# A change to a kernel

A Trainium2 kernel in Tile. Each change is traced through the code before it is run; then its result is given, and at the end why.

## The inputs

From the reference program:

~~~python
kernel_name = 'mk_adaln_d1_jaxref_r4_6d898b'
~~~

The reference program's inputs, by name, type and shape:

~~~text
L0_attn_x: float32 [2, 2048, 256]
L0_attn_qkv_w: float32 [768, 256]
L0_attn_qkv_b: float32 [768]
L0_attn_proj_w: float32 [256, 256]
L0_attn_proj_b: float32 [256]
L0_ffn_gate_w: float32 [8, 256]
L0_ffn_gate_b: float32 [8]
L0_ffn_expert_bias: float32 [8]
L0_ffn_w1: float32 [8, 256, 1024]
L0_ffn_b1: float32 [8, 1024]
L0_ffn_w2: float32 [8, 1024, 256]
L0_ffn_b2: float32 [8, 256]
L0_c: float32 [2, 256]
L0_wmod: float32 [256, 1536]
~~~

## The kernel

This version passes the check below.

~~~python
from contextlib import ExitStack
import numpy as np
import concourse.bass as bass
import concourse.tile as tile
from concourse import mybir
from concourse.bass import ds, ts
from concourse.masks import make_identity
from concourse._compat import with_exitstack
F32 = mybir.dt.float32
F32R = mybir.dt.float32r
I32 = mybir.dt.int32
AF = mybir.ActivationFunctionType
ALU = mybir.AluOpType
AX = mybir.AxisListType
NOSYNC = mybir.DependencyInfo(mybir.DependencyClass.NoSync, mybir.DependencyReason.DATA)
PSUM = bass.MemoryType.PSUM
DRAM = bass.MemoryType.DRAM
P = 128
B, N, C = 2, 2048, 256
H, D = 16, 16
NC2 = C // P
QB = 512
NQB = N // QB
TB = QB // P
NKT = N // P
NG = 4
KD = D + 1
KS = 3 * D
E, FF = 8, 1024
NF = FF // P
NTOK = B * N
NTT = NTOK // P
NEARLY = NTOK - 2 * QB
SOME = NEARLY // P - E + 1
SOME_PAIRS = -(-(SOME - E) // 2)
PAIRS = -(-(NTT - SOME - E) // 2)
SINGLES = NTT + E - 1 - SOME - 2 * PAIRS
W1ROW = NC2 * FF + NF
W2ROW = NF * C + C
NOBODY = 2.0 * NTOK
EPS = 1e-5
SCALE = D**-0.5
LEAD = 20
@with_exitstack
def adaln_block_kernel(ctx: ExitStack, tc: tile.TileContext, d: dict, out: bass.AP):
    nc = tc.nc
    def dram(shape, name):
        return dpool.tile(shape, F32, tag=name, name=name)
    dpool = ctx.enter_context(tc.tile_pool(name="scratch", bufs=1, space=DRAM))
    kd = [dram([H, 2, D // 2, 2, N], f"kd{b}") for b in range(B)]
    qd = [dram([H, 2, D // 2, 2, N], f"qd{b}") for b in range(B)]
    vd = [dram([NG, P, NKT, 4 * KD], f"vd{b}") for b in range(B)]
    hx = [dram([n, 2 * C], f"hx{n}") for n in (NEARLY, NTOK)]
    perm = dram([E * NTOK, 1], "perm")
    const = ctx.enter_context(tc.tile_pool(name="const", bufs=1))
    def ctile(shape, name, dtype=F32, pool=const):
        return pool.tile(shape, dtype, tag=name, name=name)
    cT = ctile([P, NC2, B], "cT")
    nc.sync.dma_start(out=cT, in_=d["cT"])
    ident = ctile([P, P], "ident")
    make_identity(nc, ident)
    mhalf = ctile([P, TB], "mhalf")
    nc.gpsimd.memset(mhalf, -0.5)
    xsrc = d["x"].rearrange("(i t p) c -> i p t c", t=TB, p=P)
    mods = ctile([P, 2, NC2, B], "mods")
    sb_row = [ctile([P, C], f"sb{b}") for b in range(B)]
    cb_row = [ctile([P, C], f"cb{b}") for b in range(B)]
    gapb = [ctile([P, C], f"gapb{b}") for b in range(B)]
    gb0 = ctile([P, C], "gb0")
    gbd = ctile([P, C], "gbd")
    cum = ctile([P, E], "cum")
    nc.gpsimd.memset(cum, 0.0)
    gw = ctile([P, NC2, E], "gw")
    gbias = ctile([P, 2, E], "gbias")
    ebase = ctile([P, E], "ebase")
    tri = ctile([P, P], "tri")
    ones = ctile([P, P], "ones")
    nc.gpsimd.memset(ones, 1.0)
    tokid = ctile([P, NTT], "tokid")
    rev = ctile([P, E], "rev")
    ap_ = ctx.enter_context(tc.tile_pool(name="attn_w", bufs=1))
    wk1 = ctx.enter_context(tc.tile_pool(name="work1", bufs=1))
    wk2 = ctx.enter_context(tc.tile_pool(name="work2", bufs=2))
    wk3 = ctx.enter_context(tc.tile_pool(name="work3", bufs=3))
    wk4 = ctx.enter_context(tc.tile_pool(name="work4", bufs=4))
    ptp = ctx.enter_context(tc.tile_pool(name="pt", bufs=8))
    ps_s = ctx.enter_context(tc.tile_pool(name="ps_s", bufs=3, space=PSUM))
    ps_m = ctx.enter_context(tc.tile_pool(name="ps_m", bufs=3, space=PSUM))
    ps_av = ctx.enter_context(tc.tile_pool(name="ps_av", bufs=1, space=PSUM))
    ps_w = ctx.enter_context(tc.tile_pool(name="ps_w", bufs=1, space=PSUM))
    prep = ExitStack()
    pr1 = prep.enter_context(tc.tile_pool(name="prep1", bufs=1))
    pr2 = prep.enter_context(tc.tile_pool(name="prep2", bufs=2))
    pr4 = prep.enter_context(tc.tile_pool(name="prep4", bufs=4))
    def atile(shape, name, dtype=F32):
        return ap_.tile(shape, dtype, tag=name, name=name)
    start_turn = [0]
    starting = [True]
    def wtile(name, shape=(P, QB)):
        if starting[0]:
            start_turn[0] += 1
            pool, tag = ((ps_w, "w"), (ps_s, "s"), (ps_m, "m"))[start_turn[0] % 3]
        else:
            pool, tag = ps_w, "w"
        return pool.tile(list(shape), F32, tag=tag, name=name)
    av = ps_av.tile([P, QB], F32, tag="av", name="av")
    nc.vector.memset(av, 0.0)
    def ptile(shape, name):
        return pr1.tile(shape, F32, tag=name, name=name)
    wqk = ptile([P, NC2, 4, P], "wqk")
    bqk = ptile([P, 4], "bqk")
    wv = ptile([P, NC2, C], "wv")
    vtmp = ptile([P, NG, TB, 4, KD], "vtmp")
    pwg = [atile([P, NC2, C], f"pwg{b}") for b in range(B)]
    kst = [atile([P, 2, N], f"kst{i}", F32R) for i in range(2)]
    vst = [atile([P, NKT, 4, KD], f"vst{i}") for i in range(2)]
    qst = [atile([P, 2, 2, QB], f"qst{i}", F32R) for i in range(3)]
    nmx = atile([P, P], "nmx")
    for i in range(3):
        if i < 2:
            (nc.gpsimd if i else nc.vector).memset(kst[i].bitcast(F32), 1.0)
        nc.gpsimd.memset(qst[i].bitcast(F32), 0.0)
    nc.gpsimd.memset(vtmp[:, :, :, :, D:KD].rearrange("p g t j o -> p (g t) (j o)"), 1.0)
    nc.gpsimd.memset(nmx, 0.0)
    wcol = wk1.tile([P, NC2, 2 * C], F32, tag="T", name="wcol")
    wsrc = d["wmod"].rearrange("(k p) m -> p k m", p=P)
    nc.scalar.dma_start(out=wcol, in_=wsrc[:, :, 0 : 2 * C])
    xin, css = {}, {}
    def load_x(i, key):
        xin[key] = wk3.tile([P, TB, C], F32, tag="x", name="x")
        nc.sync.dma_start(out=xin[key], in_=xsrc[i])
    def load_cs(blk):
        css[blk] = pr2.tile([P, 2, QB], F32, tag="cs", name="cs")
        nc.sync.dma_start(out=css[blk], in_=d["cs"][:, :, ts(blk, QB)])
    load_x(0, ("x", 0))
    nc.scalar.dma_start(out=wqk, in_=d["wqk"])
    nc.scalar.dma_start(out=bqk, in_=d["bqk"])
    load_cs(0)
    load_x(1, ("x", 1))
    nc.scalar.dma_start(out=wv, in_=d["wv"])
    load_cs(1)
    load_x(2, ("x", 2))
    load_x(3, ("x", 3))
    sc = ctile([P, NC2, B], "sc")
    nc.scalar.activation(sc, cT, AF.Exp, scale=-1.0)
    nc.vector.tensor_scalar_add(sc, sc, 1.0)
    nc.vector.reciprocal(sc, sc)
    nc.vector.tensor_mul(sc, cT, sc)
    pm = wtile("pm", (P, 2, NC2, B))
    for i in range(2):
        for ch in range(NC2):
            for k in range(NC2):
                nc.tensor.matmul(
                    pm[:, i, ch, :], wcol[:, k, ds(i * C + ch * P, P)], sc[:, k, :],
                    start=(k == 0), stop=(k == NC2 - 1),
                )
    nc.vector.tensor_copy(mods[:, 0], pm[:, 0])
    nc.vector.tensor_scalar_add(mods[:, 1], pm[:, 1], 1.0)
    def mod_rows():
        wrow = wk1.tile([P, NC2, 4 * C], F32, tag="dd", name="wrow")
        nc.sync.dma_start(out=wrow, in_=wsrc[:, :, 2 * C :])
        pw = wk1.tile([P, NC2, C], F32, tag="ot", name="pw")
        nc.sync.dma_start(out=pw, in_=d["pw"])
        pb = ptile([P, C], "pb")
        nc.sync.dma_start(out=pb, in_=d["pb"].partition_broadcast(P))
        vbT = ptile([P, NC2], "vbT")
        nc.sync.dma_start(out=vbT, in_=d["vbT"])
        scb = wk1.tile([P, NC2, B, P], F32, tag="T", name="scb")
        nc.gpsimd.tensor_copy(scb, sc.unsqueeze(3).to_broadcast([P, NC2, B, P]))
        vbb = ptile([P, NC2, P], "vbb")
        nc.gpsimd.tensor_copy(vbb, vbT.unsqueeze(2).to_broadcast([P, NC2, P]))
        for dst, name in ((gw, "gw"), (tri, "tri"), (tokid, "tokid")):
            nc.sync.dma_start(out=dst, in_=d[name])
        for dst, name in ((ebase, "ebase"), (rev, "rev")):
            nc.sync.dma_start(out=dst, in_=d[name].partition_broadcast(P))
        nc.sync.dma_start(out=gbias[:, 0, :], in_=d["gate_b"].partition_broadcast(P))
        nc.sync.dma_start(out=gbias[:, 1, :], in_=d["expert_bias"].partition_broadcast(P))
        yield
        for b in range(B):
            for kind in range(4):
                pg = wtile("pg", (P, C))
                for k in range(NC2):
                    nc.tensor.matmul(
                        pg, scb[:, k, b, :], wrow[:, k, ts(kind, C)],
                        start=(k == 0), stop=(k == NC2 - 1),
                    )
                if kind in (0, 3):
                    g = ptile([P, C], "g") if kind == 0 else (gb0, gbd)[b]
                    sgn = ptile([P, C], "sgn")
                    mag = ptile([P, C], "mag")
                    nc.vector.tensor_copy(g, pg)
                    nc.vector.tensor_scalar(sgn, g, 0.0, 2.0, ALU.is_ge, ALU.mult)
                    nc.vector.tensor_scalar_add(sgn, sgn, -1.0)
                    nc.vector.tensor_scalar(mag, g, -1.0, None, ALU.mult)
                    nc.vector.tensor_tensor(mag, mag, g, ALU.max)
                    nc.vector.tensor_scalar(mag, mag, 0.25, None, ALU.max)
                    nc.vector.tensor_mul(g, sgn, mag)
                    if kind == 0:
                        nc.gpsimd.tensor_tensor(
                            pwg[b], pw, g.unsqueeze(1).to_broadcast([P, NC2, C]), ALU.mult
                        )
                        nc.gpsimd.tensor_tensor(gapb[b], pb, g, ALU.mult)
                        yield
                        pv = wtile("pv", (P, C))
                        for k in range(NC2):
                            nc.tensor.matmul(
                                pv, vbb[:, k, :], pwg[b][:, k, :],
                                start=(k == 0), stop=(k == NC2 - 1),
                            )
                        nc.vector.tensor_tensor(gapb[b], gapb[b], pv, ALU.add)
                elif kind == 1:
                    nc.vector.tensor_copy(sb_row[b], pg)
                else:
                    nc.vector.tensor_scalar_add(cb_row[b], pg, 1.0)
                yield
        nc.gpsimd.tensor_tensor(gbd, gbd, gb0, ALU.subtract)
        nobody = ptile([P, E * NTT], "sgn")
        nc.gpsimd.memset(nobody, NOBODY)
        nc.sync.dma_start(out=perm.rearrange("(p r) o -> p (r o)", p=P), in_=nobody)
    scattered = {}
    def scatter(key, **args):
        one = nc.gpsimd.indirect_dma_start(**args).ins
        for other in scattered.setdefault(key, []):
            tc.declare_no_dep(one, other, reason="different rows")
        scattered[key].append(one)
    def stats(src):
        st = wk2.tile([P, TB, 6], F32, tag="st", name="st")
        mv = wk2.tile([P, TB, 2], F32, tag="mv", name="mv")
        rstd = wk2.tile([P, TB], F32, tag="rstd", name="rstd")
        shift = wk2.tile([P, TB], F32, tag="shift", name="shift")
        for t in range(TB):
            nc.vector.bn_stats(st[:, t, :], src(t))
            nc.vector.bn_aggr(mv[:, t, :], st[:, t, :])
            yield
        nc.gpsimd.tensor_scalar(rstd, mv[:, :, 1], EPS, None, ALU.add)
        nc.gpsimd.tensor_tensor(rstd, rstd, mhalf, ALU.pow)
        nc.vector.scalar_tensor_tensor(
            shift, mv[:, :, 0], -1.0, rstd, ALU.mult, ALU.mult
        )
        yield
        return shift, rstd
    def hat(eng, dst, src, shift, rstd, t):
        if eng is nc.scalar:
            eng.activation(
                dst, src, AF.Identity, bias=shift[:, t : t + 1], scale=rstd[:, t : t + 1]
            )
        else:
            eng.tensor_scalar(
                dst, src, rstd[:, t : t + 1], shift[:, t : t + 1], ALU.mult, ALU.add
            )
    def layernorm1(b, key, h, engines):
        x = xin.pop(key)
        shift, rstd = yield from stats(lambda t: x[:, t, :])
        for t in range(TB):
            hat(engines[t], x[:, t, :], x[:, t, :], shift, rstd, t)
            if t % 2:
                yield
        yield
        for ch in range(NC2):
            p = wtile("ln_t")
            for t in range(TB):
                nc.tensor.transpose(p[:, ts(t, P)], x[:, t, ts(ch, P)], ident)
            nc.scalar.activation(
                h[:, ch, :], p, AF.Identity,
                bias=mods[:, 0, ch, b : b + 1], scale=mods[:, 1, ch, b : b + 1],
            )
            yield
    def rope(h, kind, blk, dst):
        cs = css[blk]
        parts = []
        for eo in range(2):
            p = wtile("qk")
            for k in range(NC2):
                nc.tensor.matmul(
                    p, wqk[:, k, 2 * kind + eo, :], h[:, k, :],
                    start=(k == 0), stop=(k == NC2 - 1),
                )
            t = pr2.tile([P, 2, QB], F32, tag=f"t{eo}", name="t")
            for trig in range(2):
                nc.vector.scalar_tensor_tensor(
                    t[:, trig, :], p, bqk[:, 2 * kind + eo : 2 * kind + eo + 1], cs[:, trig, :],
                    ALU.add, ALU.mult,
                )
            parts.append(t)
            yield
        r, o = parts
        nc.gpsimd.tensor_tensor(r[:, 0, :], r[:, 0, :], o[:, 1, :], ALU.subtract)
        nc.gpsimd.tensor_tensor(r[:, 1, :], r[:, 1, :], o[:, 0, :], ALU.add)
        yield
        hi = pr2.tile([P, 2, QB], F32R, tag="hi", name="hi")
        nc.scalar.copy(hi, r)
        yield
        nc.gpsimd.tensor_tensor(r, r, hi.bitcast(F32), ALU.subtract)
        for l, part in enumerate((hi.bitcast(F32), r)):
            nc.sync.dma_start(out=dst[:, l, :, :, ts(blk, QB)], in_=part)
            yield
    def values(b, h, blk):
        for half in range(2):
            p = wtile("v", (P, 2, C))
            for t in range(2):
                for k in range(NC2):
                    nc.tensor.matmul(
                        p[:, t, :], h[:, k, ts(2 * half + t, P)], wv[:, k, :],
                        start=(k == 0), stop=(k == NC2 - 1),
                    )
            for t in range(2):
                nc.scalar.copy(
                    vtmp[:, :, 2 * half + t, :, 0:D],
                    p[:, t, :].rearrange("p (g j d) -> p g j d", g=NG, j=4),
                )
            yield
        nc.sync.dma_start(
            out=vd[b][:, :, ts(blk, TB), :].rearrange("g p t c -> p g (t c)"),
            in_=vtmp.rearrange("p g t j d -> p g (t j d)"),
        )
        yield
    def load_k(b, g, cols=slice(0, N)):
        k = kst[(b * NG + g) % 2]
        for j in range(2):
            s = kd[b].rearrange("h l d e n -> h l (d e) n")[4 * g + j : 4 * g + 4 : 2, :, :, cols]
            for i, l in enumerate((0, 0, 1)):
                (nc.scalar if starting[0] and j else nc.sync).dma_start(
                    out=k[ds(64 * j + D * i, D), :, cols].bitcast(F32),
                    in_=s[:, l].rearrange("p e n -> e p n"),
                )
    def load_v(b, g):
        nc.sync.dma_start(
            out=vst[(b * NG + g) % 2].rearrange("p t j d -> p t (j d)"), in_=vd[b][g]
        )
    def load_q(u):
        b, g, qb = units[u]
        for j in range(2):
            s = qd[b].rearrange("h l d e n -> h l (d e) n")[
                4 * g + j : 4 * g + 4 : 2, :, :, ts(qb, QB)
            ]
            for i, l in enumerate((0, 1, 0)):
                (nc.scalar if starting[0] and j else nc.sync).dma_start(
                    out=qst[u % 3][ds(64 * j + D * i, D), j].bitcast(F32),
                    in_=s[:, l].rearrange("p e n -> e p n"),
                )
    units = [(b, g, qb) for b in range(B) for g in range(NG) for qb in range(NQB)]
    NU = len(units)
    mxs = {}
    before = []
    def queue(one):
        if before:
            tc.add_manual_dep(one.ins, before[0].name, NOSYNC, reason="order")
        before[:] = [one.ins]
    HEADS = [(0, 0), (0, 1), (1, 0), (1, 1)]
    def max_mm(u, s, c):
        q, k = qst[u % 3], kst[u // NQB % 2]
        kc, qt = s // 4, s % 4
        p, j = HEADS[c]
        pm = ps_m.tile([P, QB], F32, tag="m", name="pm")
        one = nc.tensor.matmul(
            pm, q[0 : P - 1, j, p, ts(qt, P)], k[0 : P - 1, p, ts(kc, QB)],
            start=True, stop=True,
        )
        queue(one)
        nc.vector.tensor_reduce(mxs[u][:, 2 * j + p, qt, kc : kc + 1], pm, AX.X, ALU.max)
    def gather_max(u):
        nc.vector.tensor_reduce(
            nmx[:, 0:16].unsqueeze(2), mxs.pop(u).rearrange("p c t k -> p (c t) k"),
            AX.X, ALU.max, negate=True,
        )
    def set_shift(u):
        p = wtile("mt", (P, P))
        nc.tensor.transpose(p, nmx, ident)
        nt = wk2.tile([16, P], F32R, tag="nt", name="nt")
        nc.vector.tensor_copy(nt, p[0:16, :])
        nc.sync.dma_start(
            out=qst[u % 3][P - 1 : P]
            .bitcast(F32)
            .rearrange("o j p (t n) -> o (j p t) n", n=P),
            in_=nt.bitcast(F32),
        )
    def score(u, i, c):
        q, k = qst[u % 3], kst[u // NQB % 2]
        p, j = HEADS[c]
        s = ps_s.tile([P, QB], F32, tag="s", name="s")
        one = nc.tensor.matmul(
            s, k[:, p, ts(i, P)], q[:, j, p, :], start=True, stop=True
        )
        queue(one)
        pt = ptp.tile([P, QB], F32, tag="pt", name="pt")
        nc.scalar.activation(pt, s, AF.Exp, scale=SCALE)
        return pt
    def weigh(u, i, pts):
        v = vst[u // NQB % 2]
        for c in (1, 2, 3, 0):
            one = nc.tensor.matmul(
                av[ds(c * 32, KD), :], v[:, i, c, :], pts[c],
                start=(i == 0), stop=(i == NKT - 1),
            )
            queue(one)
    atts = {}
    def normalize(u, ot):
        b, g, qb = units[u]
        if g == 0:
            atts[b, qb] = wk4.tile([P, TB, C], F32, tag="att", name="att")
        yield
        p = wtile("ot_t", (P, TB, P))
        for t in range(TB):
            nc.tensor.transpose(p[:, t, :], ot[:, ts(t, P)], ident)
        pv = p.rearrange("p t (j r) -> p t j r", j=4)
        rec = wk2.tile([P, TB, 4], F32, tag="rec", name="rec")
        nc.vector.reciprocal(rec, pv[:, :, :, D])
        nc.vector.tensor_tensor(
            atts[b, qb][:, :, ts(g, 4 * D)].rearrange("p t (j d) -> p t j d", j=4),
            pv[:, :, :, 0:D],
            rec.unsqueeze(3).to_broadcast([P, TB, 4, D]),
            ALU.mult,
        )
        yield
    def transposed(src, copy):
        T = wk1.tile([P, NC2, QB], F32, tag="T", name="T")
        for ch in range(NC2):
            p = wtile("T_t")
            for t in range(TB):
                nc.tensor.transpose(p[:, ts(t, P)], src(t)[:, ts(ch, P)], ident)
            copy(T[:, ch, :], p)
            yield
        return T
    def finish_block(b, qb, fast):
        i = b * NQB + qb
        small = nc.vector if fast else nc.gpsimd
        load_x(i, ("r", i))
        yield
        xg = xin.pop(("r", i))
        gp = gapb[b].unsqueeze(1).to_broadcast([P, TB, C])
        small.tensor_tensor(xg, xg, gp, ALU.add)
        att = atts.pop((b, qb))
        aT = yield from transposed(lambda t: att[:, t, :], nc.scalar.copy)
        dd = wk1.tile([P, TB, 2 * C], F32, tag="dd", name="dd")
        for half in range(2):
            p = wtile("po", (P, 2, C))
            for t in range(2):
                for k in range(NC2):
                    nc.tensor.matmul(
                        p[:, t, :], aT[:, k, ts(2 * half + t, P)], pwg[b][:, k, :],
                        start=(k == 0), stop=(k == NC2 - 1),
                    )
            nc.vector.tensor_tensor(
                dd[:, ts(half, 2), C:], p, xg[:, ts(half, 2), :], ALU.add
            )
            yield
        shift, rstd = yield from stats(lambda t: dd[:, t, C:])
        h2 = dd[:, :, 0:C]
        for t in range(TB):
            hat(small, h2[:, t, :], dd[:, t, C:], shift, rstd, t)
            if t % 2:
                yield
        small.tensor_tensor(h2, h2, cb_row[b].unsqueeze(1).to_broadcast([P, TB, C]), ALU.mult)
        yield
        small.tensor_tensor(h2, h2, sb_row[b].unsqueeze(1).to_broadcast([P, TB, C]), ALU.add)
        yield
        yield
        for rows in hx:
            if (i + 1) * QB <= rows.shape[0]:
                nc.sync.dma_start(
                    out=rows[ts(i, QB), :].rearrange("(t p) c -> p t c", p=P), in_=dd
                )
        hT = yield from transposed(lambda t: h2[:, t, :], nc.scalar.copy)
        shape = [P, TB, E]
        p = wtile("gate", shape)
        for t in range(TB):
            for k in range(NC2):
                nc.tensor.matmul(
                    p[:, t, :], hT[:, k, ts(t, P)], gw[:, k, :],
                    start=(k == 0), stop=(k == NC2 - 1),
                )
        lg = wk2.tile(shape, F32, tag="lg", name="lg")
        mask = wk2.tile(shape, F32, tag="mask", name="mask")
        best = wk2.tile([P, TB], F32, tag="best", name="best")
        bb = best.unsqueeze(2).to_broadcast(shape)
        for k in range(2):
            nc.vector.tensor_tensor(
                lg, lg if k else p, gbias[:, k, :].unsqueeze(1).to_broadcast(shape), ALU.add
            )
        nc.vector.tensor_reduce(best, lg, AX.X, ALU.max)
        nc.vector.tensor_tensor(lg, lg, bb, ALU.is_equal)
        nc.vector.tensor_tensor(lg, lg, rev.unsqueeze(1).to_broadcast(shape), ALU.mult)
        nc.vector.tensor_reduce(best, lg, AX.X, ALU.max)
        nc.vector.tensor_tensor(mask, lg, bb, ALU.is_equal)
        cm = wk2.tile(shape, F32, tag="cm", name="cm")
        small.tensor_copy(cm[:, 0, :], cum)
        for t in range(TB):
            small.tensor_tensor(
                cm[:, t + 1, :] if t + 1 < TB else cum, cm[:, t, :], mask[:, t, :], ALU.add
            )
        yield
        p = wtile("rank", shape)
        nc.tensor.matmul(
            p.rearrange("p t e -> p (t e)"), tri, mask.rearrange("p t e -> p (t e)"),
            start=True, stop=False,
        )
        nc.tensor.matmul(
            p.rearrange("p t e -> p (t e)"), ones, cm.rearrange("p t e -> p (t e)"),
            start=False, stop=True,
        )
        nc.vector.tensor_tensor(lg, p, ebase.unsqueeze(1).to_broadcast(shape), ALU.add)
        nc.vector.tensor_tensor(lg, lg, mask, ALU.mult)
        nc.vector.tensor_reduce(best, lg, AX.X, ALU.add)
        row = wk2.tile([P, TB], I32, tag="row", name="row")
        nc.vector.tensor_copy(row, best)
        yield
        for t in range(TB):
            scatter(
                "perm", out=perm[:, :],
                out_offset=bass.IndirectOffsetOnAxis(ap=row[:, t : t + 1], axis=0),
                in_=tokid[:, i * TB + t : i * TB + t + 1], in_offset=None,
            )
        yield
    moe = {}
    def open_moe():
        prep.close()
        for name, bufs in (("m1", 1), ("m2", 2), ("m3", 3), ("m5", 5)):
            moe[name] = ctx.enter_context(tc.tile_pool(name=name, bufs=bufs))
        for name, n in (("some", NTT), ("all", NTT), ("odd", NTT // 2), ("slot", NTT), ("enum", E)):
            moe[name] = mtile([P, n], name)
            nc.sync.dma_start(out=moe[name], in_=d[name].partition_broadcast(P))
        moe["upto"] = mtile([P, E, E], "upto")
        nc.sync.dma_start(out=moe["upto"], in_=d["upto"].partition_broadcast(P).rearrange("p (e f) -> p e f", e=E))
        moe["part"] = mtile([P, 1], "part")
        nc.sync.dma_start(out=moe["part"], in_=d["part"])
    def mtile(shape, name, dtype=F32):
        return moe["m1"].tile(shape, dtype, tag=name, name=name)
    def tables(pairs, singles, lim, rows):
        ng, ns = pairs + singles, 2 * pairs + singles
        tt, red = nc.vector.tensor_tensor, nc.vector.tensor_reduce
        enum = moe["enum"]
        def summed(shape, vec, by, op, name):
            big = mtile(shape, "big")
            tt(big, vec, by, op)
            r = mtile(shape[:2], name)
            red(r, big, AX.X, ALU.add)
            return r
        def over(vec, n):
            return vec.unsqueeze(2).to_broadcast([P, vec.shape[1], n])
        def under(vec, n):
            return vec.unsqueeze(1).to_broadcast([P, n, vec.shape[1]])
        p = wtile("cnt", (P, E))
        nc.tensor.matmul(p, ones, cum, start=True, stop=True)
        cnt = mtile([P, E], "cnt")
        nc.vector.tensor_copy(cnt, p)
        left = summed([P, E, NTT], over(cnt, NTT), under(moe[lim], E), ALU.is_gt, "left")
        taken = moe.get("taken")
        if taken is None:
            taken = moe["taken"] = mtile([P, E], "taken")
            nc.vector.memset(taken, 0.0)
        else:
            tt(left, left, taken, ALU.subtract)
        yield
        row, te = mtile([P, ns], "lrow"), mtile([P, ng], "te")
        iw = mtile([P, ng], f"iw{lim}", I32)
        for g, n, at, gat in ((2, pairs, 0, 0), (1, singles, 2 * pairs, pairs)):
            number = left
            if g == 2:
                number = summed(
                    [P, E, NTT // 2], over(left, NTT // 2), under(moe["odd"], E), ALU.is_gt, "half"
                )
            end = summed([P, E, E], under(number, E), moe["upto"], ALU.mult, "end")
            base, where = mtile([P, E], "base"), mtile([P, E], "where")
            tt(base, end, number, ALU.subtract)
            nc.vector.scalar_tensor_tensor(where, enum, float(NTT), taken, ALU.mult, ALU.add)
            nc.vector.scalar_tensor_tensor(where, base, -float(g), where, ALU.mult, ALU.add)
            slot = moe["slot"][:, 0:n]
            shape = [P, n, E]
            oh, ge = mtile(shape, "oh"), mtile(shape, "ge")
            tt(oh, over(slot, E), under(base, n), ALU.is_ge)
            tt(ge, over(slot, E), under(end, n), ALU.is_ge)
            tt(oh, oh, ge, ALU.subtract)
            s_where = summed(shape, oh, under(where, n), ALU.mult, "s_where")
            tiles = row[:, at : at + g * n].rearrange("p (n g) -> p n g", g=g)
            for h in range(g):
                nc.vector.scalar_tensor_tensor(
                    tiles[:, :, h], slot, float(g), s_where, ALU.mult, ALU.add
                )
                if h:
                    nc.vector.tensor_scalar(tiles[:, :, h], tiles[:, :, h], float(h), None, ALU.add)
            s_te = summed(shape, oh, under(enum, n), ALU.mult, "s_te")
            nc.vector.tensor_scalar(
                iw[:, gat : gat + n], s_te, float(P), moe["part"], ALU.mult, ALU.add
            )
            if g == 2 or lim == "some":
                for bound in (end, base):
                    nc.vector.tensor_scalar(bound, bound, float(n), None, ALU.min)
                tt(base, end, base, ALU.subtract)
                nc.vector.scalar_tensor_tensor(taken, base, float(g), taken, ALU.mult, ALU.add)
                nc.vector.scalar_tensor_tensor(left, base, -float(g), left, ALU.mult, ALU.add)
            yield
        tt(row, row, ident[:, 0:ns], ALU.mult)
        rowp = mtile([P, 1], "rowp")
        red(rowp, row, AX.X, ALU.add)
        irow = mtile([P, 1], "irow", I32)
        nc.vector.tensor_copy(irow, rowp)
        who = mtile([P, P], "who")
        read = nc.gpsimd.indirect_dma_start(
            out=who, out_offset=None, in_=perm.rearrange("(r p) o -> r (p o)", p=P),
            in_offset=bass.IndirectOffsetOnAxis(ap=irow, axis=0),
        ).ins
        p = wtile("who_p", (P, P))
        nc.tensor.transpose(p, who, ident)
        tok = mtile([P, ns], "tok")
        nc.vector.tensor_copy(tok, p[:, 0:ns])
        if lim == "all":
            empty = mtile([P, singles], "empty")
            red(empty, oh, AX.X, ALU.add)
            nc.vector.tensor_scalar(empty, empty, -NOBODY, NOBODY, ALU.mult, ALU.add)
            tt(tok[:, 2 * pairs :], tok[:, 2 * pairs :], empty, ALU.add)
        iin = mtile([P, ns], f"iin{lim}", I32)
        nc.vector.tensor_scalar(iin, tok, float(NTOK - 1), None, ALU.min)
        iout = mtile([P, ns], f"iout{lim}", I32)
        nc.vector.tensor_copy(iout, tok)
        in_b1 = mtile([P, ns], f"in_b1{lim}")
        nc.vector.tensor_scalar(in_b1, tok, float(N), None, ALU.is_ge)
        yield
        for i in range(ng):
            cols = range(2 * i, 2 * i + 2) if i < pairs else range(pairs + i, pairs + i + 1)
            groups.append((iw[:, i : i + 1], cols, iin, iout, in_b1, rows, read))
    outd = out.rearrange("b n c -> (b n) c")
    groups = []
    w1s, w2s, xs, xTs, hids = {}, {}, {}, {}, {}
    def fetch(s):
        iw, cols, iin, _, _, rows, read = groups[s]
        xs[s] = []
        for i in cols:
            xs[s].append(moe["m5"].tile([P, 2 * C], F32, tag="xr", name="xr"))
            last = nc.gpsimd.indirect_dma_start(
                out=xs[s][-1], out_offset=None, in_=rows[:, :],
                in_offset=bass.IndirectOffsetOnAxis(ap=iin[:, i : i + 1], axis=0),
            ).ins
        for ws, name, width, other in ((w1s, "ew1", W1ROW, read), (w2s, "ew2", W2ROW, last)):
            ws[s] = moe["m2"].tile([P, width], F32, tag=name, name=name)
            with tc.issue_after(last if s else other):
                nc.gpsimd.indirect_dma_start(
                    out=ws[s], out_offset=None, in_=d[name],
                    in_offset=bass.IndirectOffsetOnAxis(ap=iw, axis=0),
                )
    def turn(s):
        g = len(xs[s])
        p = ps_w.tile([P, NC2, g, P], F32, tag="w", name="xT_p")
        for h in range(g):
            for k in range(NC2):
                nc.tensor.transpose(p[:, k, h, :], xs[s][h][:, ts(k, P)], ident)
        xTs[s] = moe["m2"].tile([P, NC2, g * P], F32, tag="xT", name="xT")
        nc.vector.tensor_copy(xTs[s], p.rearrange("p k g n -> p k (g n)"))
    def up(s):
        g, w, xT = len(xs[s]), w1s.pop(s), xTs.pop(s)
        hids[s] = [
            moe["m3"].tile([P, NF // 2, g * P], F32, tag="hid", name="hid") for _ in range(2)
        ]
        per = QB // (g * P)
        for f0 in range(0, NF, per):
            p = ps_m.tile([P, per, g * P], F32, tag="m", name="ph")
            for i in range(per):
                for k in range(NC2):
                    nc.tensor.matmul(
                        p[:, i, :], w[:, ds(k * FF + (f0 + i) * P, P)], xT[:, k, :],
                        start=(k == 0), stop=(k == NC2 - 1),
                    )
            for i in range(per):
                f = f0 + i
                hid = hids[s][f // 4][:, f % 4, :]
                bias = w[:, NC2 * FF + f : NC2 * FF + f + 1]
                if f0 // per % 2:
                    nc.vector.tensor_scalar(hid, p[:, i, :], bias, 0.0, ALU.add, ALU.max)
                else:
                    nc.scalar.activation(hid, p[:, i, :], AF.Relu, bias=bias)
    def down(s):
        _, cols, _, iout, in_b1, _, _ = groups[s]
        w, hid = w2s.pop(s), hids.pop(s)
        for h, (i, xr) in enumerate(zip(cols, xs.pop(s))):
            p = ps_s.tile([P, C], F32, tag="s", name="py")
            for f in range(NF):
                nc.tensor.matmul(
                    p, hid[f // 4][:, f % 4, ts(h, P)], w[:, ts(f, C)],
                    start=(f == 0), stop=(f == NF - 1),
                )
            gb = moe["m1"].tile([P, C], F32, tag="gb", name="gb")
            nc.vector.scalar_tensor_tensor(
                gb, gbd, in_b1[:, i : i + 1], gb0, ALU.mult, ALU.add
            )
            y = moe["m2"].tile([P, C], F32, tag="yo", name="yo")
            nc.vector.tensor_tensor(y, p, w[:, ds(NF * C, C)], ALU.add)
            nc.vector.tensor_tensor(y, y, gb, ALU.mult)
            nc.vector.tensor_tensor(y, y, xr[:, C:], ALU.add)
            scatter(
                "out", out=outd,
                out_offset=bass.IndirectOffsetOnAxis(ap=iout[:, i : i + 1], axis=0),
                in_=y, in_offset=None, bounds_check=NTOK - 1, oob_is_err=False,
            )
    def experts():
        fetch(0)
        fetch(1)
        yield
        turn(0)
        yield
        up(0)
        s = 0
        while s < len(groups):
            yield
            if s + 1 < len(groups):
                turn(s + 1)
            if s + 2 < len(groups):
                fetch(s + 2)
            yield
            if s + 1 < len(groups):
                up(s + 1)
            yield
            down(s)
            s += 1
    def run(gen):
        for _ in gen:
            pass
    def skewed(gens, by):
        live, turn = [], 0
        gens = list(gens)
        while gens or live:
            if gens and turn % by == 0:
                live.append(gens.pop(0))
            turn += 1
            live = [g for g in live if next(g, run) is not run]
    h0 = [pr4.tile([P, NC2, QB], F32, tag="h", name="h0") for _ in range(NQB)]
    def first(blk):
        yield from layernorm1(0, ("x", blk), h0[blk], (nc.scalar,) * TB)
        yield from rope(h0[blk], 1, blk, kd[0])
        if blk == 0:
            yield from rope(h0[0], 0, 0, qd[0])
            load_q(0)
        if blk + 2 < NQB:
            load_cs(blk + 2)
        load_k(0, 0, slice(blk * QB, (blk + 1) * QB))
    skewed([first(blk) for blk in range(NQB)], 6)
    for blk in range(NQB):
        run(values(0, h0[blk], blk))
    load_v(0, 0)
    load_cs(1)
    run(rope(h0[1], 0, 1, qd[0]))
    load_q(1)
    def rest_of_first():
        for blk in range(2, NQB):
            load_cs(blk)
            yield
            yield from rope(h0[blk], 0, blk, qd[0])
            if blk == 2:
                load_q(blk)
        yield from mod_rows()
    def second(blk):
        i = NQB + blk
        load_x(i, ("x", i))
        load_cs(blk)
        yield
        yield
        h = pr4.tile([P, NC2, QB], F32, tag="h", name="h")
        yield from layernorm1(1, ("x", i), h, (nc.gpsimd,) * TB)
        yield from rope(h, 1, blk, kd[1])
        yield from rope(h, 0, blk, qd[1])
        yield from values(1, h, blk)
    todo = [rest_of_first()] + [second(blk) for blk in range(NQB)]
    urgent, later = [], []
    def advance(queue, k=1):
        while queue and k:
            if next(queue[0], run) is run:
                queue.pop(0)
            else:
                k -= 1
    def first_experts():
        yield from tables(SOME_PAIRS, SOME - 2 * SOME_PAIRS, "some", hx[0])
        later.append(experts())
        advance(later)
    starting[0] = False
    last = None
    for T in range(-LEAD, NU * NKT):
        u, i = divmod(T, NKT)
        mu, ms = divmod(T + LEAD, NKT)
        if mu < NU and ms == 0:
            mxs[mu] = wk2.tile([P, 4, TB, 4], F32, tag="mx", name="mx")
        if T >= 0 and i == 1:
            if 3 <= u + 2 < NU:
                load_q(u + 2)
            if u % NQB == 0 and u + NQB < NU:
                load_k(*units[u + NQB][:2])
        if T >= 0 and i == 2 and u % NQB == 0 and u + NQB < NU:
            load_v(*units[u + NQB][:2])
        if ms == 0 and 0 < mu <= NU:
            set_shift(mu - 1)
        pts = []
        for c in range(4):
            if T >= 0:
                pts.append(score(u, i, c))
            if mu < NU:
                max_mm(mu, ms, c)
        if mu < NU and ms == NKT - 1:
            gather_max(mu)
        if last is not None:
            weigh(*last)
            lu, li, _ = last
            if li == NKT - 1:
                ot = wk1.tile([P, QB], F32, tag="ot", name="ot")
                nc.scalar.copy(ot, av)
                urgent.append(normalize(lu, ot))
                b, g, qb = units[lu]
                if g == NG - 1:
                    urgent.append(finish_block(b, qb, u == NU - 1))
                    if (b * NQB + qb + 1) * QB == NEARLY:
                        urgent.append(first_experts())
        last = (u, i, pts) if T >= 0 else None
        advance(urgent, 2)
        advance(todo)
        if not todo and not moe:
            open_moe()
    weigh(*last)
    ot = wk1.tile([P, QB], F32, tag="ot", name="ot")
    nc.scalar.copy(ot, av)
    urgent.append(normalize(NU - 1, ot))
    urgent.append(finish_block(B - 1, NQB - 1, True))
    urgent.append(tables(PAIRS, SINGLES, "all", hx[1]))
    while urgent:
        advance(urgent, 2)
        advance(later)
    while later:
        advance(later)
def _rope_tables():
    pos = np.arange(N, dtype=np.float32)
    inv = np.float32(1.0) / np.float32(10000.0) ** (
        np.arange(0, D, 2, dtype=np.float32) / np.float32(D)
    )
    freqs = (pos[None, :] * inv.astype(np.float32)[:, None]).astype(np.float32)
    cs = np.stack([np.cos(freqs), np.sin(freqs)], axis=1)
    return np.tile(cs, (H, 1, 1))
def kernel(**inputs):
    import concourse.bacc as _bacc
    import concourse.tile as _tile
    from concourse.bass_utils import run_bass_kernel_spmd as _run
    a = {k.removeprefix("L0_"): np.asarray(v) for k, v in inputs.items()}
    wqk, bqk = [], []
    for i in range(2):
        w = a["attn_qkv_w"][i * C : (i + 1) * C].reshape(H, D, C)
        bias = a["attn_qkv_b"][i * C : (i + 1) * C].reshape(H, D)
        for eo in range(2):
            wqk.append(w[:, eo::2].reshape(P, C))
            bqk.append(bias[:, eo::2].reshape(P))
    wqk = np.stack(wqk).transpose(2, 0, 1).reshape(NC2, P, 4, P).transpose(1, 0, 2, 3)
    def chunked(w):
        return w.reshape(NC2, P, -1).transpose(1, 0, 2)
    ew1 = np.concatenate(
        [
            a["ffn_w1"].reshape(E, NC2, P, FF).transpose(0, 2, 1, 3).reshape(E, P, NC2 * FF),
            a["ffn_b1"].reshape(E, NF, P).transpose(0, 2, 1),
        ],
        axis=2,
    ).reshape(E * P, W1ROW)
    ew2 = np.concatenate(
        [
            a["ffn_w2"].reshape(E, NF, P, C).transpose(0, 2, 1, 3).reshape(E, P, NF * C),
            np.broadcast_to(a["ffn_b2"][:, None, :], (E, P, C)),
        ],
        axis=2,
    ).reshape(E * P, W2ROW)
    f32 = np.float32
    arrays = {
        "x": a["attn_x"].reshape(NTOK, C),
        "wqk": wqk,
        "bqk": np.stack(bqk, axis=1),
        "wv": chunked(a["attn_qkv_w"][2 * C :].T),
        "vbT": a["attn_qkv_b"][2 * C :].reshape(NC2, P).T,
        "pw": chunked(a["attn_proj_w"].T),
        "pb": a["attn_proj_b"],
        "cs": _rope_tables(),
        "cT": a["c"].T.reshape(NC2, P, B).transpose(1, 0, 2),
        "wmod": a["wmod"],
        "gw": chunked(a["ffn_gate_w"].T),
        "gate_b": a["ffn_gate_b"],
        "expert_bias": a["ffn_expert_bias"],
        "ew1": ew1,
        "ew2": ew2,
        "tri": np.triu(np.ones((P, P), f32), 1),
        "tokid": np.arange(NTOK, dtype=f32).reshape(NTT, P).T,
        "ebase": np.arange(E, dtype=f32) * NTOK,
        "rev": E - np.arange(E, dtype=f32),
        "enum": np.arange(E, dtype=f32),
        "slot": np.arange(NTT, dtype=f32),
        "all": np.arange(NTT, dtype=f32) * P,
        "some": np.arange(NTT, dtype=f32) * P + P - 1,
        "odd": np.arange(NTT // 2, dtype=f32) * 2 + 1,
        "upto": np.tril(np.ones((E, E), f32)).reshape(E * E),
        "part": np.arange(P, dtype=f32).reshape(P, 1),
    }
    nc = _bacc.Bacc("TRN2", target_bir_lowering=False, num_devices=1)
    sent, d = {}, {}
    for name, v in arrays.items():
        sent[f"in_{name}"] = v = np.ascontiguousarray(v)
        d[name] = nc.dram_tensor(
            f"in_{name}", v.shape, mybir.dt.from_np(v.dtype), kind="ExternalInput"
        ).ap()
    out = nc.dram_tensor("out_x", (B, N, C), F32, kind="ExternalOutput").ap()
    with _tile.TileContext(nc, schedule_with_timeline_sim=True) as tc:
        adaln_block_kernel(tc, d, out)
    r = _run(nc, [sent], core_ids=[0])
    return r.results[0]["out_x"]
~~~

## The check

Each version is built for the chip and then run in the instruction-level simulator with its race detector on. The run must end, and the outputs must be finite and agree with the reference within bounds. A version can fail by a data race, a semaphore race, a deadlock, NaN or inf, wrong values, a read of memory that it has not written, or a refusal by the build. The simulator fills memory that was never written with NaN and refuses most reads of bytes that still belong to an earlier tile. Tile gives a tile its slot at its first write; tiles of one tag take their slots in the order in which the code first writes them, while other ready work may be reordered; a deadlock over slots is found when the kernel is built.

## Change 1, to the kernel above

~~~diff
--- before.py
+++ after.py
@@ -91,7 +91,6 @@
     prep = ExitStack()
     pr1 = prep.enter_context(tc.tile_pool(name="prep1", bufs=1))
     pr2 = prep.enter_context(tc.tile_pool(name="prep2", bufs=2))
-    pr4 = prep.enter_context(tc.tile_pool(name="prep4", bufs=4))
     def atile(shape, name, dtype=F32):
         return ap_.tile(shape, dtype, tag=name, name=name)
     start_turn = [0]
@@ -105,11 +104,11 @@
         return pool.tile(list(shape), F32, tag=tag, name=name)
     av = ps_av.tile([P, QB], F32, tag="av", name="av")
     nc.vector.memset(av, 0.0)
-    def ptile(shape, name):
-        return pr1.tile(shape, F32, tag=name, name=name)
-    wqk = ptile([P, NC2, 4, P], "wqk")
+    def ptile(shape, name, dtype=F32):
+        return pr1.tile(shape, dtype, tag=name, name=name)
+    wqk = ptile([P, 2, NC2, 4, P], "wqk", F32R)
     bqk = ptile([P, 4], "bqk")
-    wv = ptile([P, NC2, C], "wv")
+    wv = ptile([P, 2, NC2, C], "wv", F32R)
     vtmp = ptile([P, NG, TB, 4, KD], "vtmp")
     pwg = [atile([P, NC2, C], f"pwg{b}") for b in range(B)]
     kst = [atile([P, 2, N], f"kst{i}", F32R) for i in range(2)]
@@ -133,14 +132,21 @@
         css[blk] = pr2.tile([P, 2, QB], F32, tag="cs", name="cs")
         nc.sync.dma_start(out=css[blk], in_=d["cs"][:, :, ts(blk, QB)])
     load_x(0, ("x", 0))
-    nc.scalar.dma_start(out=wqk, in_=d["wqk"])
+    wqk32 = pr2.tile([P, NC2, 4, P], F32, tag="t0", name="wqk32")
+    nc.scalar.dma_start(out=wqk32, in_=d["wqk"])
     nc.scalar.dma_start(out=bqk, in_=d["bqk"])
     load_cs(0)
     load_x(1, ("x", 1))
-    nc.scalar.dma_start(out=wv, in_=d["wv"])
+    wv32 = pr2.tile([P, NC2, C], F32, tag="t1", name="wv32")
+    nc.scalar.dma_start(out=wv32, in_=d["wv"])
     load_cs(1)
     load_x(2, ("x", 2))
     load_x(3, ("x", 3))
+    def split(dst, src, eng):
+        nc.scalar.copy(dst[:, 0], src)
+        eng.tensor_tensor(dst[:, 1], src, dst[:, 0].bitcast(F32), ALU.subtract)
+    split(wqk, wqk32, nc.vector)
+    split(wv, wv32, nc.vector)
     sc = ctile([P, NC2, B], "sc")
     nc.scalar.activation(sc, cT, AF.Exp, scale=-1.0)
     nc.vector.tensor_scalar_add(sc, sc, 1.0)
@@ -161,13 +167,14 @@
         nc.sync.dma_start(out=wrow, in_=wsrc[:, :, 2 * C :])
         pw = wk1.tile([P, NC2, C], F32, tag="ot", name="pw")
         nc.sync.dma_start(out=pw, in_=d["pw"])
-        pb = ptile([P, C], "pb")
+        tmp = pr2.tile([P, 6, C], F32, tag="h", name="tmp")
+        pb = tmp[:, 3, :]
         nc.sync.dma_start(out=pb, in_=d["pb"].partition_broadcast(P))
         vbT = ptile([P, NC2], "vbT")
         nc.sync.dma_start(out=vbT, in_=d["vbT"])
         scb = wk1.tile([P, NC2, B, P], F32, tag="T", name="scb")
         nc.gpsimd.tensor_copy(scb, sc.unsqueeze(3).to_broadcast([P, NC2, B, P]))
-        vbb = ptile([P, NC2, P], "vbb")
+        vbb = tmp[:, 4, :].rearrange("p (k n) -> p k n", k=NC2)
         nc.gpsimd.tensor_copy(vbb, vbT.unsqueeze(2).to_broadcast([P, NC2, P]))
         for dst, name in ((gw, "gw"), (tri, "tri"), (tokid, "tokid")):
             nc.sync.dma_start(out=dst, in_=d[name])
@@ -185,9 +192,9 @@
                         start=(k == 0), stop=(k == NC2 - 1),
                     )
                 if kind in (0, 3):
-                    g = ptile([P, C], "g") if kind == 0 else (gb0, gbd)[b]
-                    sgn = ptile([P, C], "sgn")
-                    mag = ptile([P, C], "mag")
+                    g = tmp[:, 0, :] if kind == 0 else (gb0, gbd)[b]
+                    sgn = tmp[:, 1, :]
+                    mag = tmp[:, 2, :]
                     nc.vector.tensor_copy(g, pg)
                     nc.vector.tensor_scalar(sgn, g, 0.0, 2.0, ALU.is_ge, ALU.mult)
                     nc.vector.tensor_scalar_add(sgn, sgn, -1.0)
@@ -214,7 +221,7 @@
                     nc.vector.tensor_scalar_add(cb_row[b], pg, 1.0)
                 yield
         nc.gpsimd.tensor_tensor(gbd, gbd, gb0, ALU.subtract)
-        nobody = ptile([P, E * NTT], "sgn")
+        nobody = tmp[:, 5, :]
         nc.gpsimd.memset(nobody, NOBODY)
         nc.sync.dma_start(out=perm.rearrange("(p r) o -> p (r o)", p=P), in_=nobody)
     scattered = {}
@@ -256,24 +263,32 @@
             if t % 2:
                 yield
         yield
+        turned = []
         for ch in range(NC2):
             p = wtile("ln_t")
             for t in range(TB):
                 nc.tensor.transpose(p[:, ts(t, P)], x[:, t, ts(ch, P)], ident)
+            turned.append(p)
+            yield
+        h32 = x.rearrange("p t c -> p (t c)").rearrange("p (k n) -> p k n", k=NC2)
+        for ch, p in enumerate(turned):
             nc.scalar.activation(
-                h[:, ch, :], p, AF.Identity,
+                h32[:, ch, :], p, AF.Identity,
                 bias=mods[:, 0, ch, b : b + 1], scale=mods[:, 1, ch, b : b + 1],
             )
-            yield
+        yield
+        split(h, h32, engines[0] if b else nc.vector)
+        yield
+    PRODUCTS = [(l, m, k) for l, m in ((0, 0), (1, 0), (0, 1)) for k in range(NC2)]
     def rope(h, kind, blk, dst):
         cs = css[blk]
         parts = []
         for eo in range(2):
             p = wtile("qk")
-            for k in range(NC2):
+            for n, (l, m, k) in enumerate(PRODUCTS):
                 nc.tensor.matmul(
-                    p, wqk[:, k, 2 * kind + eo, :], h[:, k, :],
-                    start=(k == 0), stop=(k == NC2 - 1),
+                    p, wqk[:, l, k, 2 * kind + eo, :], h[:, m, k, :],
+                    start=(n == 0), stop=(n == len(PRODUCTS) - 1),
                 )
             t = pr2.tile([P, 2, QB], F32, tag=f"t{eo}", name="t")
             for trig in range(2):
@@ -298,10 +313,10 @@
         for half in range(2):
             p = wtile("v", (P, 2, C))
             for t in range(2):
-                for k in range(NC2):
+                for n, (l, m, k) in enumerate(PRODUCTS):
                     nc.tensor.matmul(
-                        p[:, t, :], h[:, k, ts(2 * half + t, P)], wv[:, k, :],
-                        start=(k == 0), stop=(k == NC2 - 1),
+                        p[:, t, :], h[:, m, k, ts(2 * half + t, P)], wv[:, l, k, :],
+                        start=(n == 0), stop=(n == len(PRODUCTS) - 1),
                     )
             for t in range(2):
                 nc.scalar.copy(
@@ -721,26 +736,24 @@
                 live.append(gens.pop(0))
             turn += 1
             live = [g for g in live if next(g, run) is not run]
-    h0 = [pr4.tile([P, NC2, QB], F32, tag="h", name="h0") for _ in range(NQB)]
+    h0 = {}
+    def split_h():
+        return pr2.tile([P, 2, NC2, QB], F32R, tag="h", name="h")
     def first(blk):
+        h0[blk] = split_h()
         yield from layernorm1(0, ("x", blk), h0[blk], (nc.scalar,) * TB)
         yield from rope(h0[blk], 1, blk, kd[0])
-        if blk == 0:
-            yield from rope(h0[0], 0, 0, qd[0])
-            load_q(0)
+        load_k(0, 0, slice(blk * QB, (blk + 1) * QB))
+        if blk < 2:
+            yield from rope(h0[blk], 0, blk, qd[0])
+            load_q(blk)
         if blk + 2 < NQB:
             load_cs(blk + 2)
-        load_k(0, 0, slice(blk * QB, (blk + 1) * QB))
+        yield from values(0, h0[blk], blk)
     skewed([first(blk) for blk in range(NQB)], 6)
-    for blk in range(NQB):
-        run(values(0, h0[blk], blk))
     load_v(0, 0)
-    load_cs(1)
-    run(rope(h0[1], 0, 1, qd[0]))
-    load_q(1)
     def rest_of_first():
         for blk in range(2, NQB):
-            load_cs(blk)
             yield
             yield from rope(h0[blk], 0, blk, qd[0])
             if blk == 2:
@@ -752,7 +765,7 @@
         load_cs(blk)
         yield
         yield
-        h = pr4.tile([P, NC2, QB], F32, tag="h", name="h")
+        h = split_h()
         yield from layernorm1(1, ("x", i), h, (nc.gpsimd,) * TB)
         yield from rope(h, 1, blk, kd[1])
         yield from rope(h, 0, blk, qd[1])
~~~

### Trace

1. Hunks in order.
- `pr4` (tag "h", 4 slots) is removed.
- `ptile` gains a dtype; `wqk` becomes [P,2,NC2,4,P] F32R and `wv` [P,2,NC2,C] F32R, both in `pr1`.
- The weights land in `wqk32` (`pr2`, tag "t0") and `wv32` (tag "t1"); `split` writes the high and low halves.
- `mod_rows`: `pb`, `vbb`, `g`, `sgn`, `mag`, `nobody` become rows 3, 4, 0, 1, 2, 5 of `tmp` [P,6,C], `pr2` tag "h".
- `layernorm1`: both PSUM tiles "ln_t" are filled first, then evacuated into `h32`, a view of `x`, then split into `h`.
- `rope` and `values`: six products per accumulation group, float32r operands.
- `h0[blk]` comes from `pr2` tag "h" (2 slots); `first` now includes `values` and the q-rope for blk 0 and 1; `load_cs` leaves `rest_of_first`.
- `second` takes `h` from `split_h`.

2. Tag "h" at the start. `prep2` has `bufs=2`. `skewed` starts `first(blk)` at turns 0, 6, 12, 18. The first writes, `split(h, h32, ...)`, come in the order h0[0], h0[1], h0[2], h0[3]. h0[2] needs the slot of h0[0], whose last readers are the matmuls in `values(0, h0[0], 0)`.

3. Yields of `first(0)`. `stats` yields 4+1 = 5, the hat loop 2, one bare yield, 2 after the transposes, 1 after the activations, 1 after `split`: 12. Call n of `next` runs at turn start+n−1. `split` runs on call 12: turn 11 for blk 0, 17 for blk 1, 23 for blk 2, 29 for blk 3. `rope` has 2+1+1+2 = 6 yields. For blk 0 the k-rope covers calls 13–18, the q-rope 19–24 (with `load_k` at the start of call 19), and `values` 25–27. In turns: k-rope 12–17, q-rope 18–23, `values` matmuls at turns 24 and 25. So `split` of h0[2] is written at turn 23, before the last readers of h0[0] at turns 24–25.

4. Does that form a cycle through tag "h" itself? Tile may move ready work past a write that waits for a slot, so the question is whether `values(0, h0[0])` needs anything held behind `split` of h0[2]. It needs `wv`, h0[0], `vtmp` and a PSUM tile from `wtile("v")`. With `starting[0]` true, `wtile` rotates over tags "w" (1 slot), "s" (3), "m" (3).

5. Count `start_turn`. `pm` is 1 (s). The `ln_t` allocations are on calls 9 and 10.
- Turns 8, 9: blk 0 ln_t, 2 (m), 3 (w); evacuated at turn 10.
- Turns 12, 13: blk 0 k, 4 (s), 5 (m).
- Turns 14, 15: blk 1 ln_t, 6 (w), 7 (s).
- Turn 18: blk 0 q 8 (m), blk 1 k 9 (w). Turn 19: 10 (s), 11 (m).
- Turns 20, 21: blk 2 ln_t, 12 (w), 13 (s); evacuated at turn 22 into x of blk 2, with no need for an "h" slot.
- Turn 24: blk 0 v 14 (m), blk 1 q 15 (w), blk 2 k 16 (s). Turn 25: blk 0 v 17 (m), blk 1 q 18 (w), blk 2 k 19 (s).
Tiles 14 and 17 precede any blk 2 tile in tag "m", so blk 0's `values` completes and h0[0] is released. h0[2] gets its slot.

6. h0[3] (turn 29) needs h0[1], last read at turns 30–31. Turn 26, 27: blk 3 ln_t, 20 (m), 21 (w). Turn 30: blk 1 v 22 (s), blk 2 v 23 (m), blk 3 k 24 (w). Turn 31: blk 1 v 25 (s), blk 2 v 26 (m), blk 3 k 27 (w). Blk 1's tiles are in "s", behind 16 and 19, which only need h0[2]. `vtmp` chains blk 0, then blk 1 and blk 2 within turn 30: blk 1 half 0, blk 2 half 0, blk 1 half 1, blk 2 half 1, and only at turn 32 the two DMAs.

7. That interleave touches data. `values` writes `vtmp[:, :, 2 * half + t, :, 0:D]`, one tile from `pr1` shared by all blocks. Blk 2 has no q-rope, so its `values` starts on call 19, turn 12+18 = 30. Blk 1's starts on call 25, turn 6+24 = 30. Program order:
- turn 30: blk 1 writes slots 0, 1; blk 2 overwrites slots 0, 1.
- turn 31: blk 1 writes slots 2, 3; blk 2 overwrites slots 2, 3.
- turn 32: `dma_start(out=vd[b][:, :, ts(blk, TB), :]...)` for blk 1, then for blk 2.
Tile orders these by trace order, so no race is reported, but both DMAs store blk 2's values. Batch 0 keys 512–1023 are weighed with V of tokens 1024–1535. If the run gets that far, the outputs are finite and wrong. Blk 0 (24–26) and blk 3 (36–38) are alone.

8. Tag "cs", 2 slots. css[0], css[1] load up front. `load_cs(2)` is called after blk 0's q-rope: call 25, turn 24. Blk 2's k-rope starts on its call 13, turn 12+12 = 24. `live` holds blk 0 first, so `css[2]` exists when `cs = css[blk]` runs. `load_cs(3)` is at turn 6+24 = 30, and blk 3's k-rope at 18+12 = 30, after blk 1 in the list. No KeyError. css[2] takes css[0]'s slot, last read at turn 19; css[3] takes css[1]'s, last read at turn 25. Both stay live for `rest_of_first`, and `second(0)` loads only after that generator ends.

9. Tags "t0", "t1", "hi". `wqk32` is 4 KiB, equal to `t`; `wv32` is 2 KiB. Both release after `split`. At turns 18–23 blk 0's q-rope and blk 1's k-rope hold two slots each; the previous t0 is last read by the DMA at turn 17. At 24–29 blk 1 q and blk 2 k do likewise. Blk 2's t tiles wait on h0[2], which step 5 frees. Two slots are enough.

10. After `starting[0] = False`, `wtile` always uses "w", `bufs=1`. `second` calls `layernorm1`, where `turned` holds two "w" tiles. Tile ch 0 is written by transposes of `x[:, t, 0:128]`. Tile ch 1 needs the single slot, so tile 0 must release, after `activation(h32[:, 0, :], p, ...)`. `h32[:, 0, :]` is flat columns 0–511 of `x`, that is `x[:, 0, :]` and `x[:, 1, :]`. The ch 1 transposes read `x[:, 0, 128:256]` and `x[:, 1, 128:256]`, and are traced earlier, so the activation's write must follow them (write after read). Cycle: the ch 1 transposes wait for slot "w"; the slot waits for the ch 0 activation; the activation waits for the ch 1 transposes. No reordering breaks it. In `first` the rotation put the two tiles in different tags (step 5); in `second(0)` it does not.

11. Remaining places. `tmp` takes h0[2]'s slot after the q-rope at blk 2; rows 0–5 are disjoint, and `nobody` is 256 = E·NTT wide. `g` for b = 1 overwrites row 0 after its readers, ordered within the tile. Space: "h" was 4×4 KiB and is now 2×8 KiB; `wqk` and `wv` grow by 6 KiB; `pb`, `vbb`, `g`, `sgn`, `mag` free 5 KiB. The net is +1 KiB. `tensor_tensor` with a float32r output on VectorE and GpSimd is new; the Trainium skill does not say whether it is allowed, so a refusal at trace time stays possible. Each group has `start` on product 0 only, and the `values` groups run one after the other.

12. Ranking. The slot cycle of step 10 holds on every schedule and is found at build, before any simulation, so it precedes the certain wrong values of step 7. A refusal of the float32r output could come earlier, but nothing printed shows one. The forecast is a deadlock found at build.

Verdict before the run: it deadlocks (chance of passing: 2 in 100).

### Result

The version deadlocked.

~~~text
DeadlockException: Deadlock detected!
Tile x_4536 (needed by I-4537, InstDMACopy from kernel.py::130) is waiting for a slot of tag 'x' (without tag= or offset=, a tile's tag is its name) of pool 'work3' (bufs=3); all of that tag's slots are held by x_1250, x_2349, x_3431.
Tile cs_3433 (needed by I-3434, InstDMACopy from kernel.py::133) is waiting for a slot of tag 'cs' (without tag= or offset=, a tile's tag is its name) of pool 'prep2' (bufs=2); all of that tag's slots are held by cs_1252, cs_2351.
Tile ot_t_1641 (needed by I-1642, InstMatmult from kernel.py::419) is waiting for a slot of tag 'w' of pool 'ps_w' (bufs=1); all of that tag's slots are held by ln_t_1601.
If the tiles on a line above must be live at the same time, raise bufs= for their tag or give some of them another tag.
  line 911, in kernel: with _tile.TileContext(nc, schedule_with_timeline_sim=True) as tc:
~~~

## Trying a fix

Step 10's cycle: ln_t_1601 is second(0)'s first tile, holding "w"; ot_t_1641 queues there, likely ahead of the second ln_t. The x and cs lines follow from it. Evacuation needs a per-channel view of x. The try also runs values whole in first, for step 7.

~~~diff
--- before.py
+++ after.py
@@ -264,19 +264,19 @@
                 yield
         yield
-        turned = []
         for ch in range(NC2):
             p = wtile("ln_t")
             for t in range(TB):
                 nc.tensor.transpose(p[:, ts(t, P)], x[:, t, ts(ch, P)], ident)
-            turned.append(p)
-            yield
-        h32 = x.rearrange("p t c -> p (t c)").rearrange("p (k n) -> p k n", k=NC2)
-        for ch, p in enumerate(turned):
             nc.scalar.activation(
-                h32[:, ch, :], p, AF.Identity,
+                x[:, :, ts(ch, P)], p.rearrange("p (t n) -> p t n", n=P), AF.Identity,
                 bias=mods[:, 0, ch, b : b + 1], scale=mods[:, 1, ch, b : b + 1],
             )
-        yield
-        split(h, h32, engines[0] if b else nc.vector)
+            yield
+        yield
+        for ch in range(NC2):
+            split(
+                h[:, :, ch, :].rearrange("p l (t n) -> p l t n", n=P),
+                x[:, :, ts(ch, P)], engines[0] if b else nc.vector,
+            )
         yield
     PRODUCTS = [(l, m, k) for l, m in ((0, 0), (1, 0), (0, 1)) for k in range(NC2)]
@@ -750,5 +750,5 @@
         if blk + 2 < NQB:
             load_cs(blk + 2)
-        yield from values(0, h0[blk], blk)
+        run(values(0, h0[blk], blk))
     skewed([first(blk) for blk in range(NQB)], 6)
     load_v(0, 0)
~~~

Each ln_t tile is now evacuated where it is filled, into the 128 columns per t that its own transposes read, so nothing later holds "w". Layernorm keeps its 12 yields. Blocks 1 and 2 still reach values at turn 30, but block 1's store is traced before block 2 overwrites vtmp. In tag "h", values of block 0 at turn 24 still precedes block 2's k-rope. Left open are the unseen SBUF total and the accuracy of the float32r products. Chance of passing: 80 in 100.

The patched version passed the check.

The run confirms the two hunks together: the deadlock is gone and the outputs agree. The patched version was not run on a chip. Neither hunk ran alone, so step 7's wrong values rest on the code. The first hunk cures the slot cycle. It gives up the delay that let both `ln_t` tiles be filled before either was evacuated; the second gives up the yields inside `values` in `first`. The split products stay. The check shows no other fault.

## Why change 1 failed

The rule comes from the code and the message: a tag's slot is freed only after its tile's last reader, and tiles of one tag are first written in code order. So the held tile's reader must not wait, directly or through others, for a tile that needs its slot; with one slot that is any later tile of the tag.

Before the change each activation wrote the separate `h`, inside the `ch` loop, before the next `ln_t` was filled.

By the count of yields, `second(0)` fills its ch 0 tile at T = 15. At T = 16 `advance(urgent, 2)` runs `normalize` before `advance(todo)` reaches ch 1, so the waiter that the message names comes between the two.

For `vtmp` the rule is that trace order decides the data: with one shared tile, a block's store must be traced before another block's writes to the same bytes.

On a chip. The build stops while the instructions are being ordered, so no program exists and nothing reaches a chip.

The trace in hindsight. Step 10 decided it: one "w" slot, two `ln_t` tiles, and the write after read on `x`. It did not place `second(0)` in the main loop, so it left out the tile written between the two; the cycle is the same with one more link. The doubt of steps 11 and 12 about a float32r output of `tensor_tensor` is settled for the check: the patched version keeps `split` and passes on VectorE and GpSimd. Step 6 places all four halves of `values` for blocks 1 and 2 within turn 30; the second halves fall in turn 31, as step 7 counts, and the order is the same.

To carry over. When a change delays a PSUM evacuation past the next allocation, or writes the result over the source tile, check at every call site which tag and `bufs` the allocator gives. Then check whether the held tile's reader must follow an instruction that needs the same slot. When generators are interleaved, check that a shared staging tile is stored before another generator writes it.
